# A change to a kernel

A Trainium2 kernel in raw Bass. Each change is traced through the code before it is run; then its result is given, and at the end why.

## The inputs

From the reference program:

~~~python
kernel_name = 'mk_audio_tower_d1_tok_audfeat768_r4_106b0e'
~~~

The reference program's inputs, by name, type and shape:

~~~text
x: float32 [16, 750, 192]
L0_attn_Wq: float32 [192, 192]
L0_attn_bq: float32 [192]
L0_attn_Wk: float32 [192, 192]
L0_attn_bk: float32 [192]
L0_attn_Wv: float32 [192, 192]
L0_attn_bv: float32 [192]
L0_attn_Wp: float32 [192, 192]
L0_attn_bp: float32 [192]
L0_ffn_weights_in: float32 [21, 192]
L0_ffn_weights_out: float32 [21, 192]
~~~

## The kernel

This version passes the check below. Parts that the changes do not touch are left out, as marked.

~~~python
import concourse.bass as bass
from concourse import mybir
from contextlib import ExitStack
def audio_tower_kernel(nc, x, Wq, bq, Wk, bk, Wv, bv, Wp, bp, W_in, W_out, out):
    F32, F32R = mybir.dt.float32, mybir.dt.float32r
    ALU = mybir.AluOpType
    ACT = mybir.ActivationFunctionType
    AX = mybir.AxisListType
    NBATCH, ROWS, D = x.shape
    SEGMENT, DILATION = 128, 2
    SEGTOK = SEGMENT // DILATION
    NTOK = -(-ROWS // SEGMENT) * SEGTOK
    P = 128
    NT = NTOK // P
    LAST = (ROWS - (NT - 1) * P * DILATION + DILATION - 1) // DILATION
    HD = 16
    HEADS = D // HD
    CH = D // 2
    GH = CH // HD
    NODES = W_in.shape[0]
    XD = D + NODES
    LEAVES = 32
    PAIRS = NBATCH // 2
    BANK = 512
    PAD = 256
    SCALE = float(D) ** -0.5
    EPS = 1e-5
    TREE_STEPS = 11
    A0 = 128
    B0 = D - A0
    CONSTANTS = 11
    STEPS_AT_END = 5.0
    ctx = ExitStack()
    with ctx:
        def sb(name, shape, dt=F32):
            return ctx.enter_context(nc.sbuf_tensor(name, shape, dt))
        def sem(name):
            return ctx.enter_context(nc.semaphore(name))
        ident = sb("ident", [P, P])
        head_mask = sb("head_mask", [CH, CH])
# ... lines 41 to 94 left out
        h2_ext = sb("h2_ext", [P, 2, NT, XD])
# ... lines 96 to 99 left out
        logits = sb("logits", [P, 2, NT, NODES])
        gelu = sb("gelu", [P, 2 * NT, NODES])
# ... lines 102 to 105 left out
        coef_split = sb("coef_split", [P, 2 * NT, 4 * LEAVES])
        coef_t = sb("coef_t", [P, 2, NT * P], F32R)
        result = sb("result", [P, 2 * NT, D])
        psum = ctx.enter_context(nc.psum_tensor("psum", [P, 8 * BANK], F32))
        def bank(b, n=1):
            return psum[:, b * BANK:(b + n) * BANK]
        def tiles_in(b, width):
            return bank(b, 2).rearrange("p (t c) -> p t c", c=PAD)[:, 0:NT, 0:width]
# ... lines 114 to 117 left out
        SW = P + NODES
        s_ps = bank(0)[:, 0:NT * SW].rearrange("p (t c) -> p t c", c=SW)
        coef_ps = [bank(b) for b in (6, 7)]
# ... lines 121 to 123 left out
        ffn_ps = bank(5, 3).rearrange("p (t c) -> p t c", c=PAD)[:, :, 0:D]
# ... lines 125 to 134 left out
        ident_built, const_built, tiles_cleared = sem("ident_built"), sem("const_built"), sem("tiles_cleared")
# ... lines 136 to 139 left out
        wp_router_done, setup_dve = sem("wp_router_done"), sem("setup_dve")
# ... lines 141 to 158 left out
        stats2_done, moments2_done, var2_done, rstd2_done, logits_done = (
            sem("stats2_done"), sem("moments2_done"), sem("var2_done"), sem("rstd2_done"), sem("logits_done"))
        gelu_done, coef_high_done, coef_done = sem("gelu_done"), sem("coef_high_done"), sem("coef_done")
        tree_step = sem("tree_step")
        coef_t_done, coef_t_copied, ffn_done, result_done = sem("coef_t_done"), sem("coef_t_copied"), sem("ffn_done"), sem("result_done")
        wait_passed = sem("wait_passed")
        stored = sem("stored")
        def wait(eng, semaphore, count):
            if not (isinstance(count, int) and count <= 0):
                eng.wait_ge(semaphore, count)
        def wait_first(eng, semaphore, count):
            eng.wait_ge(semaphore, count)
            eng.nop().then_inc(wait_passed, 1)
        def schedule(eng, slot, looped=PAIRS - 1):
            slot(None, None, (0, 0), None)
            slot(None, (0, 0), (0, 1), None)
            slot((0, 0), (0, 1), (1, 0), None)
            slot((0, 1), (1, 0), (1, 1), None)
            slot((1, 0), (1, 1), (2, 0), 0)
            slot((1, 1), (2, 0), (2, 1), None)
            with eng.Fori(2, looped) as j:
                slot((j, 0), (j, 1), (j + 1, 0), j - 1)
                slot((j, 1), (j + 1, 0), (j + 1, 1), None)
            for j in range(looped, PAIRS - 1):
                slot((j, 0), (j, 1), (j + 1, 0), j - 1)
                slot((j, 1), (j + 1, 0), (j + 1, 1), None)
            last = PAIRS - 1
            slot((last, 0), (last, 1), None, last - 1)
            slot((last, 1), None, None, None)
            slot(None, None, None, last)
        def number(batch):
            return 2 * batch[0] + batch[1]
        def ended_before(b, pair):
            if b is None:
                return None if pair is None else (PAIRS - 1, 1)
            if b[1] == 1:
                return b[0], 0
            return None if isinstance(b[0], int) and b[0] == 0 else (b[0] - 1, 1)
        def seg_half(s):
            return slice(s * SEGTOK, (s + 1) * SEGTOK)
        def is_ahead(batch):
            return batch[1] == 0 and not (isinstance(batch[0], int) and batch[0] == 0)
        def next_ahead(m):
            if m is None or m[1] == 0 or (isinstance(m[0], int) and m[0] == PAIRS - 1):
                return None
            return m[0] + 1, 0
        coef4 = coef_split[:, :, :].bitcast(F32R).rearrange("p t (s e l) -> p t s e l", e=2, l=LEAVES)
        coef4_f = coef_split[:, :, :].rearrange("p t (s e l) -> p t s e l", e=2, l=LEAVES)
        coef_twice = coef[:, :, :].unsqueeze(2).to_broadcast([P, 2 * NT, 2, LEAVES])
        block = ctx.enter_context(nc.Block())
        @block.sync
        def _(sp):
            def load_x(batch):
                j, p = batch
                rows = x[bass.ds(number(batch), 1), :, :].rearrange("a r c -> (a r) c")
                whole = rows[0:(NT - 1) * P * DILATION, :].rearrange("(t q s) c -> q t s c", q=P, s=DILATION)
                sp.dma_start(x_tok[p][:, 0:NT - 1, 0:D], whole[:, :, 0, :]).then_inc(x_loaded[p], 16)
                rest = rows[(NT - 1) * P * DILATION:ROWS, :].rearrange("(q s) c -> q s c", s=DILATION)
                sp.dma_start(x_tok[p][0:LAST, NT - 1, 0:D], rest[:, 0, :]).then_inc(x_loaded[p], 16)
            sp.dma_start(w_in[:, :], W_in).then_inc(w_in_loaded, 16)
            sp.wait_ge(tiles_cleared, 2)
            load_x((0, 0))
            sp.dma_start(wp_nat[:, :, :], Wp.rearrange("(h o) i -> o h i", h=2)).then_inc(wp_loaded, 16)
            for col, b in ((bp_col, bp), (bv_col, bv), (bk_col, bk)):
                sp.dma_start(col[:, :], b.rearrange("(g c) -> c g", g=2),
                             allow_slow_non_contiguous=True).then_inc(biases_loaded, 16)
            sp.dma_start(bp_row[0:1, 0:D], bp.rearrange("(a c) -> a c", a=1)).then_inc(biases_loaded, 16)
            load_x((0, 1))
            sp.wait_ge(tiles_cleared, 4)
            for part in (0, 32):
                sp.dma_start(bq_raw[part:part + 1, :], bq.rearrange("(a c) -> a c", a=1)).then_inc(biases_loaded, 16)
            first = NODES // 2
            for s in range(4):
                at = s * LEAVES
                sp.dma_start(w_out_raw[at:at + NODES - 1, :], W_out[1:NODES, :]).then_inc(w_out_loaded, 16)
                sp.dma_start(w_out_raw[at + NODES - 1:at + NODES - 1 + NODES - first, :],
                             W_out[NODES - 1:NODES, :].to_broadcast([NODES - first, D])).then_inc(w_out_loaded, 16)
            def store(pair):
                sp.wait_ge(result_done, pair + 1)
                dst = out[bass.ds(2 * pair, 2), :, :].rearrange("a (t q) c -> q (a t) c", q=P)
                sp.dma_start(dst, result[:, :, :]).then_inc(stored, 16)
            def slot(b, n, m, pair):
                if n is not None and not (isinstance(n[0], int) and n[0] + 1 >= PAIRS):
                    sp.wait_ge(h_done, number(n) + 1)
                    load_x((n[0] + 1, n[1]))
                if pair is not None:
                    store(pair)
            schedule(sp, slot, looped=PAIRS - 2)
            sp.wait_ge(stored, 16 * PAIRS)
        @block.gpsimd
        def _(pool):
            for i in range(2):
                nc.gpsimd.memset(x_tok[i][:, NT - 1, 0:D], 0.0).then_inc(tiles_cleared, 1)
            nc.gpsimd.memset(ident[:, :], 0.0).then_inc(const_built, 1)
            nc.gpsimd.memset(head_mask[:, :], float(HD) ** -0.5).then_inc(const_built, 1)
            pool.wait_ge(const_built, 2)
# ... lines 255 to 272 left out
            HALF = NODES // 2
            flat_logits = logits[:, :, :, :].rearrange("p b t n -> p (b t) n")
            def step(pair, k, instruction):
                instruction.then_inc(tree_step, 1)
                wait_first(pool, tree_step, TREE_STEPS * pair + k if isinstance(pair, int) else pair * TREE_STEPS + k)
            def twice(a):
                return a.unsqueeze(3).to_broadcast([P, 2 * NT, a.shape[2], 2])
            child = reach[:, :, 1:NODES].rearrange("p t (n c) -> p t n c", c=2)
            def tree_paths(pair):
                wait_first(pool, logits_done, 2 * pair + 2)
                nc.gpsimd.tensor_scalar(child[:, :, :, 1], flat_logits[:, :, 0:HALF], 0.0, None, ALU.is_gt)
                step(pair, 1, nc.gpsimd.tensor_scalar(child[:, :, :, 0], flat_logits[:, :, 0:HALF], 0.0, None, ALU.is_le))
                for k, (lo, hi) in enumerate(((3, 7), (7, 15), (15, NODES))):
                    kids = reach[:, :, lo:hi].rearrange("p t (n c) -> p t n c", c=2)
                    step(pair, 2 + k, nc.gpsimd.tensor_tensor(kids, kids, twice(reach[:, :, (lo - 1) // 2:(hi - 1) // 2]), ALU.mult))
                step(pair, 5, nc.gpsimd.tensor_tensor(tail1[:, :], reach[:, :, HALF], reach[:, :, 5], ALU.add))
                step(pair, 6, nc.gpsimd.tensor_tensor(tail2[:, :], tail1[:, :], reach[:, :, 6], ALU.add))
            def tree_coefficients(pair):
                pool.wait_ge(gelu_done, pair + 1)
                head = coef[:, :, 0:NODES - 1].rearrange("p t (n c) -> p t n c", c=2)
                step(pair, 7, nc.gpsimd.tensor_tensor(head, child, twice(gelu[:, :, 0:HALF]), ALU.mult))
                step(pair, 8, nc.gpsimd.tensor_tensor(reach[:, :, NODES - 1], reach[:, :, NODES - 1], tail2[:, :], ALU.add))
                step(pair, 9, nc.gpsimd.tensor_tensor(coef[:, :, NODES - 1:NODES - 1 + NODES - HALF], reach[:, :, HALF:NODES],
                                                      gelu[:, :, HALF:NODES], ALU.mult))
                step(pair, 10, nc.gpsimd.tensor_scalar(tail1[:, :], gelu[:, :, NODES - 1], STEPS_AT_END, None, ALU.mult))
                step(pair, 11, nc.gpsimd.tensor_tensor(coef[:, :, LEAVES - 2], coef[:, :, LEAVES - 2], tail1[:, :], ALU.add))
            def second_moments(b):
                wait_first(pool, moments2_done, NT * (number(b) + 1))
                nc.gpsimd.tensor_scalar(var2[:, :], moments2[:, :, 1], EPS, None, ALU.add).then_inc(var2_done, 1)
                pool.wait_ge(var2_done, number(b) + 1)
                nc.gpsimd.tensor_tensor(rstd2[:, :], var2[:, :], minus_half[:, :], ALU.pow).then_inc(rstd2_done, 1)
                pool.wait_ge(rstd2_done, number(b) + 1)
                wait(pool, gelu_done, b[0])
                nc.gpsimd.tensor_tensor(logits[:, b[1], :, :], h2_ext[:, b[1], :, D:XD],
                                        rstd2[:, :].unsqueeze(2).to_broadcast([P, NT, NODES]),
                                        ALU.mult).then_inc(logits_done, 1)
            def slot(b, n, m, pair):
                ended = ended_before(b, pair)
                if ended is not None:
                    second_moments(ended)
                if pair is not None:
                    tree_paths(pair)
                if pair is not None:
                    tree_coefficients(pair)
                if n is not None:
                    wait_first(pool, moments1_done, NT * (number(n) + 1))
                    nc.gpsimd.tensor_scalar(var1[:, :], moments1[:, :, 1], EPS, None, ALU.add).then_inc(var1_done, 1)
                    pool.wait_ge(var1_done, number(n) + 1)
                    nc.gpsimd.tensor_tensor(rstd1[:, :], var1[:, :], minus_half[:, :], ALU.pow).then_inc(rstd1_done, 1)
                if b is not None:
                    pool.wait_ge(q_rsum_done, number(b) + 1)
                    wait(pool, q_ch_done, 2 * number(b))
                    for g in range(2):
                        h = slice(g * CH, (g + 1) * CH)
                        nc.gpsimd.tensor_tensor(q_norm[:, :, h].rearrange("p t (h c) -> p t h c", c=HD),
                                                q_exp[:, :, h].rearrange("p t (h c) -> p t h c", c=HD),
                                                q_rsum[:, :, g * GH:(g + 1) * GH].unsqueeze(3).to_broadcast([P, NT, GH, HD]),
                                                ALU.mult).then_inc(q_norm_done, 1)
                if n is not None:
                    wait_first(pool, y_done, NT * (number(n) + 1))
                    nc.gpsimd.tensor_copy(y[:, :, D:2 * A0], y[:, :, A0:D]).then_inc(y_twice_done, 1)
            schedule(pool, slot)
        @block.scalar
        def _(act):
            for i, w in enumerate((Wq, Wv, Wk)):
                rows = w.rearrange("(h o) i -> o h i", h=2)
                act.dma_start(w_nat[:, i, :, 0:D], rows).then_inc(w_loaded, 16)
                act.dma_start(w_nat[:, i, :, D:2 * A0], rows[:, :, A0:D]).then_inc(w_loaded, 16)
            def copy_tokens(batch):
                for c in range(2):
                    act.wait_ge(x_ch_done, 2 * number(batch) + c + 1)
                    nc.scalar.activation(x_ch[:, c, :, 0:P],
                                         x_ch_ps[c][0:CH, 0:NT * P].rearrange("p (t c) -> p t c", c=P),
                                         ACT.Copy).then_inc(x_ch_copied, 1)
            def slot(b, n, m, pair):
                if b is not None:
                    for c in range(2):
                        act.wait_ge(yt_done, 2 * number(b) + c + 1)
                        nc.scalar.activation(yt[:, c, :], yt_ps[c][:, 0:NT * P], ACT.Copy).then_inc(yt_high_done, 1)
                if m is not None and not is_ahead(m):
                    copy_tokens(m)
                if n is None and m is not None:
                    act.wait_ge(w_transposed, 1)
                    for a in range(2):
                        nc.scalar.activation(w_hi[:, a, :].rearrange("p (m o) -> p m o", m=3), w_ps[:, a],
                                             ACT.Copy).then_inc(w_high_done, 1)
                if n is not None:
                    act.wait_ge(seg_rz_done, number(n) + 1)
                    for t in range(NT):
                        nc.scalar.activation(h_ext[n[1]][:, t, :], h_ps[:, t, 0:XD], ACT.Copy,
                                             scale=seg_rz[:, t:t + 1]).then_inc(h_copied, 1)
                if pair is not None:
                    act.wait_ge(logits_done, 2 * pair + 2)
                    nc.scalar.activation(gelu[:, :, :], logits[:, :, :, :].rearrange("p b t n -> p (b t) n"),
                                         ACT.Gelu).then_inc(gelu_done, 1)
                if b is not None:
                    act.wait_ge(k_shift_done, number(b) + 1)
                    for g in range(2):
                        nc.scalar.activation(k_exp[:, g, :], k_ps[g][0:CH, 0:NT * P], ACT.Exp,
                                             bias=k_shift[:, g:g + 1],
                                             accum_out=k_sum[:, g:g + 1]).then_inc(k_exp_done, 1)
                if b is not None:
                    act.wait_ge(q_shifted, NT * number(b) + 1)
                    nc.scalar.activation(v_tok[:, 0, :], qv_ps[:, 0, D:2 * D], ACT.Copy).then_inc(v_copied, 1)
                    def copy_values():
                        act.wait_ge(q_shifted, NT * (number(b) + 1))
                        nc.scalar.activation(v_tok[:, 1:NT, :], qv_ps[:, 1:NT, D:2 * D], ACT.Copy).then_inc(v_copied, 1)
                    if pair is not None:
                        copy_values()
                    act.wait_ge(k_tok_done, number(b) + 1)
                    nc.scalar.activation(k_tok[:, :, :].rearrange("p t (g c) -> p t g c", c=CH), k_tok_ps, ACT.Copy).then_inc(k_tok_copied, 1)
                    if pair is None:
                        copy_values()
                    nc.scalar.activation(q_exp[:, :, :], q_exp[:, :, :], ACT.Exp).then_inc(q_exp_done, 1)
                if pair is not None:
                    act.wait_ge(tree_step, TREE_STEPS * (pair + 1))
                    nc.scalar.activation(coef4[:, :, :, 0, :], coef_twice, ACT.Copy).then_inc(coef_high_done, 1)
                if b is not None:
                    for g in range(2):
                        act.wait_ge(q_ch_done, 2 * number(b) + g + 1)
                        nc.scalar.activation(q_ch[:, g, :], q_ch_ps[g][0:CH, 0:NT * P], ACT.Copy).then_inc(q_ch_copied, 1)
                if pair is not None:
                    for i in range(2):
                        act.wait_ge(coef_t_done, 2 * pair + i + 1)
                        nc.scalar.activation(coef_t[:, i, :], coef_ps[i][:, 0:NT * P], ACT.Copy).then_inc(coef_t_copied, 1)
                if m is not None:
                    act.wait_ge(s_shifted, 2 * (number(m) + 1))
                    nc.scalar.activation(seg_p[:, :, :], seg_p[:, :, :], ACT.Exp, scale=SCALE).then_inc(seg_exp_done, 1)
                if next_ahead(m) is not None:
                    copy_tokens(next_ahead(m))
                if m is not None:
                    if n is None:
                        act.wait_ge(const_built, CONSTANTS)
                    act.wait_ge(seg_pt_done, number(m) + 1)
                    for s in range(2):
                        h = seg_half(s)
                        nc.scalar.activation(seg_pt[h, :, h], seg_pt_ps[:, :, h], ACT.Copy).then_inc(seg_pt_copied, 1)
            schedule(act, slot, looped=PAIRS - 2)
        @block.vector
        def _(dve):
            steps = [0]
            def step(instruction):
                steps[0] += 1
                instruction.then_inc(setup_dve, 1)
                dve.wait_ge(setup_dve, steps[0])
# ... lines 418 to 425 left out
            def split_weights():
                for a in range(2):
                    dve.wait_ge(w_high_done, 2)
                    step(nc.vector.tensor_tensor(w_lo[:, a, :].rearrange("p (m o) -> p m o", m=3), w_ps[:, a],
                                                 w_hi[:, a, :].bitcast(F32).rearrange("p (m o) -> p m o", m=3), ALU.subtract))
            def extend_projection():
                dve.wait_ge(wp_transposed, 1)
                step(nc.vector.tensor_copy(wp_ext[:, :, 0:D], wp_ps))
                dve.wait_ge(wp_router_done, 1)
                step(nc.vector.tensor_copy(wp_ext[:, :, D:XD], wp_router_ps))
                dve.wait_ge(biases_loaded, 16 * 6)
                step(nc.vector.tensor_copy(bp_row[0:1, D:XD], bp_router_ps))
                for g in range(2):
                    step(nc.vector.tensor_scalar(bv_diag[:, g, :], head_mask[:, :], bv_col[:, g:g + 1], None, ALU.mult))
                nc.vector.nop().then_inc(wp_ready, 1)
            def finish_constants():
                step(nc.vector.tensor_copy(bq_round[:, :], bq_raw[:, :]))
                step(nc.vector.tensor_copy(bq_split[0:32, :], bq_round[0:32, :].bitcast(F32)))
                step(nc.vector.tensor_tensor(bq_split[32:64, :], bq_raw[32:64, :], bq_round[32:64, :].bitcast(F32), ALU.subtract))
                dve.wait_ge(m_const_done, 1)
                step(nc.vector.tensor_copy(m_const[:, :, :], m_const_ps))
                nc.vector.nop().then_inc(const_ready, 1)
                dve.wait_ge(w_out_loaded, 16 * 8)
                step(nc.vector.tensor_copy(w_out_round[:, :], w_out_raw[:, :]))
                step(nc.vector.tensor_copy(w_out_split[0:64, :], w_out_round[0:64, :].bitcast(F32)))
                step(nc.vector.tensor_tensor(w_out_split[64:P, :], w_out_raw[64:P, :], w_out_round[64:P, :].bitcast(F32), ALU.subtract))
                nc.vector.nop().then_inc(const_ready, 1)
            def by_head(a):
                return a.rearrange("p t (h c) -> p t h c", c=HD)
            def moments(source, stats, stats_done, result_, result_done_, count):
                for t in range(NT):
                    nc.vector.bn_stats(stats[:, t, :], source[:, t, 0:D]).then_inc(stats_done, 1)
                wait_first(dve, stats_done, NT * count)
                for t in range(NT):
                    nc.vector.bn_aggr(result_[:, t, :], stats[:, t, :]).then_inc(result_done_, 1)
            def slot(b, n, m, pair):
                nb = None if b is None else number(b)
                nn = None if n is None else number(n)
                nm = None if m is None else number(m)
                def add_residual(first, end):
                    dve.wait_ge(out_done, NT * nb + end)
                    nc.vector.tensor_tensor(h2_ext[:, b[1], first:end, :], out_ps[:, first:end, :], h_ext[b[1]][:, first:end, :],
                                            ALU.add).then_inc(h2_done, 1)
                def normalise():
                    dve.wait_ge(rstd1_done, nn + 1)
                    wait(dve, yt_done, 2 * nn)
                    for t in range(NT):
                        nc.vector.tensor_scalar(y[:, t, 0:D], h_ext[n[1]][:, t, 0:D], moments1[:, t, 0:1], rstd1[:, t:t + 1],
                                                ALU.subtract, ALU.mult).then_inc(y_done, 1)
                def shift_queries(t):
                    dve.wait_ge(qv_done, NT * nb + t + 1)
                    q_ps = qv_ps[:, t, 0:D].rearrange("p (h c) -> p h c", c=HD)
                    nc.vector.tensor_reduce(q_max[:, t, :], q_ps, AX.X, ALU.max).then_inc(q_max_done, 1)
                    dve.wait_ge(q_max_done, NT * nb + t + 1)
                    nc.vector.tensor_tensor(q_exp[:, t, :].rearrange("p (h c) -> p h c", c=HD), q_ps,
                                            q_max[:, t, :].unsqueeze(2).to_broadcast([P, HEADS, HD]),
                                            ALU.subtract).then_inc(q_shifted, 1)
# ... lines 483 to 496 left out
                if b is not None:
# ... lines 498 to 503 left out
                    dve.wait_ge(k_neg_done, nb + 1)
                    nc.vector.tensor_tensor(k_shift[:, :], k_neg[:, :], bk_col[:, :], ALU.add).then_inc(k_shift_done, 1)
                    wait(dve, q_norm_done, 2 * nb)
                    for t in range(NT):
                        shift_queries(t)
                if n is not None:
                    dve.wait_ge(h_copied, NT * (nn + 1))
                    moments(h_ext[n[1]], stats1, stats1_done, moments1, moments1_done, nn + 1)
                if b is not None:
                    dve.wait_ge(q_exp_done, nb + 1)
                    nc.vector.tensor_reduce(q_sum[:, :, :], by_head(q_exp[:, :, :]), AX.X, ALU.add).then_inc(q_sum_done, 1)
                    dve.wait_ge(q_sum_done, nb + 1)
                    nc.vector.reciprocal(q_rsum[:, :, :], q_sum[:, :, :]).then_inc(q_rsum_done, 1)
                    dve.wait_ge(kv_done, nb + 1)
                    nc.vector.tensor_tensor(kv[:, :, :], kv_ps, head_mask[:, :].unsqueeze(1).to_broadcast([CH, 2, CH]),
                                            ALU.mult).then_inc(kv_masked, 1)
                    nc.vector.reciprocal(k_rsum[:, :], k_sum[:, :]).then_inc(k_rsum_done, 1)
                if pair is not None:
                    dve.wait_ge(coef_high_done, pair + 1)
                    nc.vector.tensor_tensor(coef4[:, :, :, 1, :], coef_twice, coef4_f[:, :, :, 0, :],
                                            ALU.subtract).then_inc(coef_done, 1)
                if n is not None and pair is None:
                    normalise()
                if b is not None:
                    dve.wait_ge(mix_done, nb + 1)
                    dve.wait_ge(k_rsum_done, nb + 1)
                    for g in range(2):
                        nc.vector.scalar_tensor_tensor(mix[:, g, :], mix_ps[:, g, :], k_rsum[:, g:g + 1], m_const[:, g, :],
                                                       ALU.mult, ALU.add).then_inc(mix_ready, 1)
                if m is not None:
                    dve.wait_ge(s_done, NT * (nm + 1))
# ... lines 535 to 539 left out
                    for s in range(2):
                        h = seg_half(s)
                        nc.vector.tensor_tensor(seg_p[h, :, :], s_ps[h, :, h],
                                                s_max[h, :].unsqueeze(2).to_broadcast([SEGTOK, NT, SEGTOK]),
                                                ALU.subtract).then_inc(s_shifted, 1)
                if n is not None and pair is not None:
                    normalise()
                if pair is not None:
                    dve.wait_ge(ffn_done, pair + 1)
                    wait(dve, stored, pair * 16)
                    nc.vector.tensor_tensor(result[:, :, :], ffn_ps, h2_ext[:, :, :, 0:D].rearrange("p b t c -> p (b t) c"),
                                            ALU.add).then_inc(result_done, 1)
                if n is None and m is not None:
                    split_weights()
                    dve.wait_ge(const_built, CONSTANTS)
                if b is not None:
                    wait(dve, logits_done, nb - 1)
                    wait(dve, result_done, b[0])
                    add_residual(0, NT - 1)
                if b is not None:
                    add_residual(NT - 1, NT)
# ... lines 561 to 566 left out
        def _(pe):
# ... lines 568 to 572 left out
            def transpose_weights():
                pe.wait_ge(w_loaded, 16 * 6)
                for i in range(3):
                    for a in range(2):
                        for h in range(2):
                            last_ = nc.tensor.transpose(w_ps[:, a, i, h * CH:(h + 1) * CH],
                                                        w_nat[:, i, h, a * A0:(a + 1) * A0], ident[0:CH, 0:CH])
                last_.then_inc(w_transposed, 1)
# ... lines 581 to 596 left out
            def mix_biases():
                pe.wait_ge(wp_ready, 1)
                for g in range(2):
                    nc.tensor.matmul(m_const_ps[:, g, :], bv_diag[:, g, :], wp_ext[:, g, :], start=True, stop=False)
                    last_ = nc.tensor.matmul(m_const_ps[:, g, :], head_share[0:1, :], bp_row[0:1, :], start=False, stop=True)
                last_.then_inc(m_const_done, 1)
            HIGH_A, B_CHUNK, LOW_A = range(3)
            passes = [(HIGH_A, w_hi, 0), (HIGH_A, w_lo, 0), (LOW_A, w_hi, 0), (B_CHUNK, w_hi, 1), (B_CHUNK, w_lo, 1)]
            def transposes(out_, tiles, width):
                for t, tile in enumerate(tiles):
                    last_ = nc.tensor.transpose(out_[0:width, t * P:(t + 1) * P], tile, ident[:, :])
                return last_
            def slot(b, n, m, pair):
                nb = None if b is None else number(b)
                nn = None if n is None else number(n)
                nm = None if m is None else number(m)
                def keys(g):
                    for i, (c, w, a) in enumerate(passes):
                        if g == 0 and i == 0:
                            pe.wait_ge(yt_high_done, 2 * nb + 1)
                        if g == 0 and c == LOW_A:
                            pe.wait_ge(yt_low_done, 2 * nb + 1)
                        if g == 0 and c == B_CHUNK:
                            pe.wait_ge(yt_low_done, 2 * nb + 2)
                        at = 2 * D + g * CH
                        last_ = nc.tensor.matmul(k_ps[g][0:CH, 0:NT * P], w[:, a, at:at + CH], yt[:, c, :],
                                                 start=(i == 0), stop=(i == len(passes) - 1))
                    last_.then_inc(k_done, 1)
                def queries_and_values(t):
                    for i, (c, w, a) in enumerate(passes):
                        last_ = nc.tensor.matmul(qv_ps[:, t, 0:2 * D], yt[:, c, t * P:(t + 1) * P], w[:, a, 0:2 * D],
                                                 start=(i == 0), stop=(i == len(passes) - 1))
                        if i == 0:
                            nc.tensor.matmul(qv_ps[:, t, 0:D], ones_r[:, :], bq_split[:, :],
                                             start=False, stop=False, skip_group_check=True)
                    last_.then_inc(qv_done, 1)
                def token_transposes(batch):
                    pe.wait_ge(x_loaded[batch[1]], 32 * (batch[0] + 1))
                    for c in range(2):
                        transposes(x_ch_ps[c], [x_tok[batch[1]][:, t, c * CH:(c + 1) * CH] for t in range(NT)],
                                   CH).then_inc(x_ch_done, 1)
                def scores(t):
                    for c in range(2):
                        last_ = nc.tensor.matmul(s_ps[:, t, :], x_ch[:, c, t, 0:P], x_ch[:, c, t, :],
                                                 start=(c == 0), stop=(c == 1))
                    last_.then_inc(s_done, 1)
                def mixed(t):
                    for g in range(2):
                        last_ = nc.tensor.matmul(out_ps[:, t, :], q_ch[:, g, t * P:(t + 1) * P], mix[:, g, :],
                                                 start=(g == 0), stop=(g == 1))
                    last_.then_inc(out_done, 1)
                if b is not None:
                    pe.wait_ge(y_twice_done, nb + 1)
                    if isinstance(b[0], int) and nb == 0:
                        pe.wait_ge(const_ready, 1)
                    if b[1] == 1:
                        wait(pe, result_done, b[0])
                    transposes(yt_ps[0], [y[:, t, 0:A0] for t in range(NT)], P).then_inc(yt_done, 1)
                    if n is not None:
                        pe.wait_ge(seg_pt_copied, 2 * (nn + 1))
# ... lines 657 to 679 left out
                if m is not None:
                    if n is None:
                        pe.wait_ge(router_ready, 2)
                    pe.wait_ge(x_ch_copied, 2 * (nm + 1))
                    if pair is not None:
                        scores(0)
                if b is not None:
                    for g in range(2):
                        pe.wait_ge(k_exp_done, 2 * nb + g + 1)
                        for t in range(NT):
                            last_ = nc.tensor.transpose(k_tok_ps[:, t, g, :], k_exp[:, g, t * P:(t + 1) * P],
                                                        ident[0:CH, 0:CH])
                    last_.then_inc(k_tok_done, 1)
                if m is not None:
                    if pair is None:
                        scores(0)
                    scores(1)
                if b is not None:
                    pe.wait_ge(k_tok_copied, nb + 1)
# ... lines 699 to 704 left out
                    last_.then_inc(kv_done, 1)
                if m is not None:
                    scores(2)
                if b is not None:
                    pe.wait_ge(kv_masked, nb + 1)
                    for g in range(2):
                        last_ = nc.tensor.matmul(mix_ps[:, g, :], kv[:, g, :], wp_ext[:, g, :], start=True, stop=True)
# ... lines 712 to 715 left out
                ahead = next_ahead(m)
                if ahead is not None:
                    token_transposes(ahead)
                if pair is not None:
                    pe.wait_ge(coef_done, pair + 1)
                    for i in range(2):
                        transposes(coef_ps[i], [coef_split[:, i * NT + t, :] for t in range(NT)], P).then_inc(coef_t_done, 1)
                if b is not None:
                    pe.wait_ge(q_ch_copied, 2 * (nb + 1))
                    pe.wait_ge(mix_ready, 2 * (nb + 1))
                    if n is not None:
                        pe.wait_ge(h_copied, NT * (nn + 1))
                    mixed(0)
                if pair is not None:
                    pe.wait_ge(coef_t_copied, 2 * pair + 2)
                    if isinstance(pair, int) and pair == 0:
                        pe.wait_ge(const_ready, 2)
# ... lines 733 to 748 left out
                    last_.then_inc(seg_pt_done, 1)
                if b is not None:
                    mixed(2)
            schedule(pe, slot, looped=PAIRS - 2)
    return nc
_INS = ["x", "L0_attn_Wq", "L0_attn_bq", "L0_attn_Wk", "L0_attn_bk", "L0_attn_Wv", "L0_attn_bv", "L0_attn_Wp",
        "L0_attn_bp", "L0_ffn_weights_in", "L0_ffn_weights_out"]
def kernel(**inputs):
# ... lines 757 to 762 left out
    for name in _INS:
        a = _np.ascontiguousarray(inputs[name])
        arrays[f"in_{name}_dram"] = a
        args.append(nc.dram_tensor(f"in_{name}_dram", a.shape, _mybir.dt.from_np(a.dtype), kind="ExternalInput").ap())
    batches, rows, width = inputs["x"].shape
    tokens = -(-rows // 128) * 64
    args.append(nc.dram_tensor("out_0_dram", (batches, tokens, width), _mybir.dt.float32, kind="ExternalOutput").ap())
# ... lines 770 to 773 left out
~~~

## The check

Each version is built for the chip and then run in the instruction-level simulator with its race detector on. The run must end, and the outputs must be finite and agree with the reference within bounds. A version can fail by a data race, a semaphore race, a deadlock, NaN or inf, wrong values, a read of memory that it has not written, or a refusal by the build. The simulator fills memory that was never written with NaN and refuses most reads of bytes that still belong to an earlier tile. The race detector takes semaphore waits and drains, with what follows from them, as order. Queue order serves between TensorE's matmuls and transposes, except in the row-tile case below; on another engine it does not order a compute instruction's write after an earlier compute instruction's read, whatever the distance. It also counts as data races, when nothing orders them, two engines on one PSUM bank and 32-partition quadrant, reads included; two matmuls from different row tiles of one tiling mode into one bank and quadrant; and two Pool instructions in which different Q7 cores both read or both write the same 16 partitions, the cores being counted from each operand's start partition. A wait on an engine's compute instruction covers its earlier compute instructions. Most reads of SBUF or PSUM bytes last written under another tensor's name are refused, padding included.

## Change 1, to the kernel above

~~~diff
--- before.py
+++ after.py
@@ -162,6 +162,7 @@
         tree_step = sem("tree_step")
         coef_t_done, coef_t_copied, ffn_done, result_done = sem("coef_t_done"), sem("coef_t_copied"), sem("ffn_done"), sem("result_done")
         wait_passed = sem("wait_passed")
+        result_staged = sem("result_staged")
         stored = sem("stored")
         def wait(eng, semaphore, count):
             if not (isinstance(count, int) and count <= 0):
@@ -175,17 +176,21 @@
             slot((0, 0), (0, 1), (1, 0), None)
             slot((0, 1), (1, 0), (1, 1), None)
             slot((1, 0), (1, 1), (2, 0), 0)
-            slot((1, 1), (2, 0), (2, 1), None)
+            slot((1, 1), (2, 0), (2, 1), 0)
             with eng.Fori(2, looped) as j:
                 slot((j, 0), (j, 1), (j + 1, 0), j - 1)
-                slot((j, 1), (j + 1, 0), (j + 1, 1), None)
+                slot((j, 1), (j + 1, 0), (j + 1, 1), j - 1)
             for j in range(looped, PAIRS - 1):
                 slot((j, 0), (j, 1), (j + 1, 0), j - 1)
-                slot((j, 1), (j + 1, 0), (j + 1, 1), None)
+                slot((j, 1), (j + 1, 0), (j + 1, 1), j - 1)
             last = PAIRS - 1
             slot((last, 0), (last, 1), None, last - 1)
-            slot((last, 1), None, None, None)
+            slot((last, 1), None, None, last - 1)
             slot(None, None, None, last)
+        def stages(b, pair):
+            tree = pair if b is None or b[1] == 0 else None
+            products = pair if b is None or b[1] == 1 else None
+            return tree, products
         def number(batch):
             return 2 * batch[0] + batch[1]
         def ended_before(b, pair):
@@ -197,11 +202,9 @@
         def seg_half(s):
             return slice(s * SEGTOK, (s + 1) * SEGTOK)
         def is_ahead(batch):
-            return batch[1] == 0 and not (isinstance(batch[0], int) and batch[0] == 0)
+            return batch[1] == 1
         def next_ahead(m):
-            if m is None or m[1] == 0 or (isinstance(m[0], int) and m[0] == PAIRS - 1):
-                return None
-            return m[0] + 1, 0
+            return None if m is None or m[1] == 1 else (m[0], 1)
         coef4 = coef_split[:, :, :].bitcast(F32R).rearrange("p t (s e l) -> p t s e l", e=2, l=LEAVES)
         coef4_f = coef_split[:, :, :].rearrange("p t (s e l) -> p t s e l", e=2, l=LEAVES)
         coef_twice = coef[:, :, :].unsqueeze(2).to_broadcast([P, 2 * NT, 2, LEAVES])
@@ -234,14 +237,14 @@
                 sp.dma_start(w_out_raw[at + NODES - 1:at + NODES - 1 + NODES - first, :],
                              W_out[NODES - 1:NODES, :].to_broadcast([NODES - first, D])).then_inc(w_out_loaded, 16)
             def store(pair):
-                sp.wait_ge(result_done, pair + 1)
+                sp.wait_ge(result_done, 2 * (pair + 1))
                 dst = out[bass.ds(2 * pair, 2), :, :].rearrange("a (t q) c -> q (a t) c", q=P)
                 sp.dma_start(dst, result[:, :, :]).then_inc(stored, 16)
             def slot(b, n, m, pair):
                 if n is not None and not (isinstance(n[0], int) and n[0] + 1 >= PAIRS):
                     sp.wait_ge(h_done, number(n) + 1)
                     load_x((n[0] + 1, n[1]))
-                if pair is not None:
+                if stages(b, pair)[1] is not None:
                     store(pair)
             schedule(sp, slot, looped=PAIRS - 2)
             sp.wait_ge(stored, 16 * PAIRS)
@@ -289,6 +292,7 @@
                 step(pair, 6, nc.gpsimd.tensor_tensor(tail2[:, :], tail1[:, :], reach[:, :, 6], ALU.add))
             def tree_coefficients(pair):
                 pool.wait_ge(gelu_done, pair + 1)
+                wait(pool, coef_done, pair)
                 head = coef[:, :, 0:NODES - 1].rearrange("p t (n c) -> p t n c", c=2)
                 step(pair, 7, nc.gpsimd.tensor_tensor(head, child, twice(gelu[:, :, 0:HALF]), ALU.mult))
                 step(pair, 8, nc.gpsimd.tensor_tensor(reach[:, :, NODES - 1], reach[:, :, NODES - 1], tail2[:, :], ALU.add))
@@ -310,10 +314,12 @@
                 ended = ended_before(b, pair)
                 if ended is not None:
                     second_moments(ended)
-                if pair is not None:
-                    tree_paths(pair)
-                if pair is not None:
-                    tree_coefficients(pair)
+                tree, _ = stages(b, pair)
+                if tree is not None:
+                    tree_paths(tree)
+                    if not (isinstance(tree, int) and tree == 0):
+                        wait_first(pool, stored, 16 * tree)
+                    nc.gpsimd.tensor_copy(result[:, 0:NT, :], h2_ext[:, 0, :, 0:D]).then_inc(result_staged, 1)
                 if n is not None:
                     wait_first(pool, moments1_done, NT * (number(n) + 1))
                     nc.gpsimd.tensor_scalar(var1[:, :], moments1[:, :, 1], EPS, None, ALU.add).then_inc(var1_done, 1)
@@ -331,6 +337,8 @@
                 if n is not None:
                     wait_first(pool, y_done, NT * (number(n) + 1))
                     nc.gpsimd.tensor_copy(y[:, :, D:2 * A0], y[:, :, A0:D]).then_inc(y_twice_done, 1)
+                if tree is not None:
+                    tree_coefficients(tree)
             schedule(pool, slot)
         @block.scalar
         def _(act):
@@ -345,6 +353,7 @@
                                          x_ch_ps[c][0:CH, 0:NT * P].rearrange("p (t c) -> p t c", c=P),
                                          ACT.Copy).then_inc(x_ch_copied, 1)
             def slot(b, n, m, pair):
+                tree, products = stages(b, pair)
                 if b is not None:
                     for c in range(2):
                         act.wait_ge(yt_done, 2 * number(b) + c + 1)
@@ -361,10 +370,9 @@
                     for t in range(NT):
                         nc.scalar.activation(h_ext[n[1]][:, t, :], h_ps[:, t, 0:XD], ACT.Copy,
                                              scale=seg_rz[:, t:t + 1]).then_inc(h_copied, 1)
-                if pair is not None:
-                    act.wait_ge(logits_done, 2 * pair + 2)
-                    nc.scalar.activation(gelu[:, :, :], logits[:, :, :, :].rearrange("p b t n -> p (b t) n"),
-                                         ACT.Gelu).then_inc(gelu_done, 1)
+                if products is not None:
+                    act.wait_ge(tree_step, TREE_STEPS * (pair + 1))
+                    nc.scalar.activation(coef4[:, :, :, 0, :], coef_twice, ACT.Copy).then_inc(coef_high_done, 1)
                 if b is not None:
                     act.wait_ge(k_shift_done, number(b) + 1)
                     for g in range(2):
@@ -377,21 +385,19 @@
                     def copy_values():
                         act.wait_ge(q_shifted, NT * (number(b) + 1))
                         nc.scalar.activation(v_tok[:, 1:NT, :], qv_ps[:, 1:NT, D:2 * D], ACT.Copy).then_inc(v_copied, 1)
-                    if pair is not None:
-                        copy_values()
                     act.wait_ge(k_tok_done, number(b) + 1)
                     nc.scalar.activation(k_tok[:, :, :].rearrange("p t (g c) -> p t g c", c=CH), k_tok_ps, ACT.Copy).then_inc(k_tok_copied, 1)
-                    if pair is None:
-                        copy_values()
+                    copy_values()
                     nc.scalar.activation(q_exp[:, :, :], q_exp[:, :, :], ACT.Exp).then_inc(q_exp_done, 1)
-                if pair is not None:
-                    act.wait_ge(tree_step, TREE_STEPS * (pair + 1))
-                    nc.scalar.activation(coef4[:, :, :, 0, :], coef_twice, ACT.Copy).then_inc(coef_high_done, 1)
+                if tree is not None:
+                    act.wait_ge(logits_done, 2 * pair + 2)
+                    nc.scalar.activation(gelu[:, :, :], logits[:, :, :, :].rearrange("p b t n -> p (b t) n"),
+                                         ACT.Gelu).then_inc(gelu_done, 1)
                 if b is not None:
                     for g in range(2):
                         act.wait_ge(q_ch_done, 2 * number(b) + g + 1)
                         nc.scalar.activation(q_ch[:, g, :], q_ch_ps[g][0:CH, 0:NT * P], ACT.Copy).then_inc(q_ch_copied, 1)
-                if pair is not None:
+                if products is not None:
                     for i in range(2):
                         act.wait_ge(coef_t_done, 2 * pair + i + 1)
                         nc.scalar.activation(coef_t[:, i, :], coef_ps[i][:, 0:NT * P], ACT.Copy).then_inc(coef_t_copied, 1)
@@ -407,7 +413,7 @@
                     for s in range(2):
                         h = seg_half(s)
                         nc.scalar.activation(seg_pt[h, :, h], seg_pt_ps[:, :, h], ACT.Copy).then_inc(seg_pt_copied, 1)
-            schedule(act, slot, looped=PAIRS - 2)
+            schedule(act, slot)
         @block.vector
         def _(dve):
             steps = [0]
@@ -461,6 +467,7 @@
             def slot(b, n, m, pair):
                 nb = None if b is None else number(b)
                 nn = None if n is None else number(n)
+                _, products = stages(b, pair)
                 nm = None if m is None else number(m)
                 def add_residual(first, end):
                     dve.wait_ge(out_done, NT * nb + end)
@@ -509,6 +516,10 @@
                 if n is not None:
                     dve.wait_ge(h_copied, NT * (nn + 1))
                     moments(h_ext[n[1]], stats1, stats1_done, moments1, moments1_done, nn + 1)
+                if products is not None:
+                    dve.wait_ge(coef_high_done, pair + 1)
+                    nc.vector.tensor_tensor(coef4[:, :, :, 1, :], coef_twice, coef4_f[:, :, :, 0, :],
+                                            ALU.subtract).then_inc(coef_done, 1)
                 if b is not None:
                     dve.wait_ge(q_exp_done, nb + 1)
                     nc.vector.tensor_reduce(q_sum[:, :, :], by_head(q_exp[:, :, :]), AX.X, ALU.add).then_inc(q_sum_done, 1)
@@ -518,11 +529,7 @@
                     nc.vector.tensor_tensor(kv[:, :, :], kv_ps, head_mask[:, :].unsqueeze(1).to_broadcast([CH, 2, CH]),
                                             ALU.mult).then_inc(kv_masked, 1)
                     nc.vector.reciprocal(k_rsum[:, :], k_sum[:, :]).then_inc(k_rsum_done, 1)
-                if pair is not None:
-                    dve.wait_ge(coef_high_done, pair + 1)
-                    nc.vector.tensor_tensor(coef4[:, :, :, 1, :], coef_twice, coef4_f[:, :, :, 0, :],
-                                            ALU.subtract).then_inc(coef_done, 1)
-                if n is not None and pair is None:
+                if n is not None and products is None:
                     normalise()
                 if b is not None:
                     dve.wait_ge(mix_done, nb + 1)
@@ -542,19 +549,20 @@
                         nc.vector.tensor_tensor(seg_p[h, :, :], s_ps[h, :, h],
                                                 s_max[h, :].unsqueeze(2).to_broadcast([SEGTOK, NT, SEGTOK]),
                                                 ALU.subtract).then_inc(s_shifted, 1)
-                if n is not None and pair is not None:
+                if n is not None and products is not None:
                     normalise()
-                if pair is not None:
+                if products is not None:
                     dve.wait_ge(ffn_done, pair + 1)
-                    wait(dve, stored, pair * 16)
-                    nc.vector.tensor_tensor(result[:, :, :], ffn_ps, h2_ext[:, :, :, 0:D].rearrange("p b t c -> p (b t) c"),
+                    dve.wait_ge(result_staged, pair + 1)
+                    nc.vector.tensor_tensor(result[:, 0:NT, :], ffn_ps[:, 0:NT], result[:, 0:NT, :], ALU.add).then_inc(result_done, 1)
+                    nc.vector.tensor_tensor(result[:, NT:2 * NT, :], ffn_ps[:, NT:2 * NT], h2_ext[:, 1, :, 0:D],
                                             ALU.add).then_inc(result_done, 1)
-                if n is None and m is not None:
-                    split_weights()
-                    dve.wait_ge(const_built, CONSTANTS)
                 if b is not None:
                     wait(dve, logits_done, nb - 1)
-                    wait(dve, result_done, b[0])
+                    if b[1] == 0:
+                        wait(dve, result_staged, b[0])
+                    else:
+                        wait(dve, result_done, 2 * b[0])
                     add_residual(0, NT - 1)
                 if b is not None:
                     add_residual(NT - 1, NT)
@@ -609,6 +617,7 @@
             def slot(b, n, m, pair):
                 nb = None if b is None else number(b)
                 nn = None if n is None else number(n)
+                _, products = stages(b, pair)
                 nm = None if m is None else number(m)
                 def keys(g):
                     for i, (c, w, a) in enumerate(passes):
@@ -649,8 +658,8 @@
                     pe.wait_ge(y_twice_done, nb + 1)
                     if isinstance(b[0], int) and nb == 0:
                         pe.wait_ge(const_ready, 1)
-                    if b[1] == 1:
-                        wait(pe, result_done, b[0])
+                    if b[1] == 0:
+                        wait(pe, result_done, 2 * (b[0] - 1))
                     transposes(yt_ps[0], [y[:, t, 0:A0] for t in range(NT)], P).then_inc(yt_done, 1)
                     if n is not None:
                         pe.wait_ge(seg_pt_copied, 2 * (nn + 1))
@@ -681,8 +690,6 @@
                     if n is None:
                         pe.wait_ge(router_ready, 2)
                     pe.wait_ge(x_ch_copied, 2 * (nm + 1))
-                    if pair is not None:
-                        scores(0)
                 if b is not None:
                     for g in range(2):
                         pe.wait_ge(k_exp_done, 2 * nb + g + 1)
@@ -691,8 +698,7 @@
                                                         ident[0:CH, 0:CH])
                     last_.then_inc(k_tok_done, 1)
                 if m is not None:
-                    if pair is None:
-                        scores(0)
+                    scores(0)
                     scores(1)
                 if b is not None:
                     pe.wait_ge(k_tok_copied, nb + 1)
@@ -705,6 +711,10 @@
                     last_.then_inc(kv_done, 1)
                 if m is not None:
                     scores(2)
+                if products is not None:
+                    pe.wait_ge(coef_done, pair + 1)
+                    for i in range(2):
+                        transposes(coef_ps[i], [coef_split[:, i * NT + t, :] for t in range(NT)], P).then_inc(coef_t_done, 1)
                 if b is not None:
                     pe.wait_ge(kv_masked, nb + 1)
                     for g in range(2):
@@ -716,17 +726,13 @@
                 ahead = next_ahead(m)
                 if ahead is not None:
                     token_transposes(ahead)
-                if pair is not None:
-                    pe.wait_ge(coef_done, pair + 1)
-                    for i in range(2):
-                        transposes(coef_ps[i], [coef_split[:, i * NT + t, :] for t in range(NT)], P).then_inc(coef_t_done, 1)
                 if b is not None:
                     pe.wait_ge(q_ch_copied, 2 * (nb + 1))
                     pe.wait_ge(mix_ready, 2 * (nb + 1))
                     if n is not None:
                         pe.wait_ge(h_copied, NT * (nn + 1))
                     mixed(0)
-                if pair is not None:
+                if products is not None:
                     pe.wait_ge(coef_t_copied, 2 * pair + 2)
                     if isinstance(pair, int) and pair == 0:
                         pe.wait_ge(const_ready, 2)
@@ -749,7 +755,7 @@
                     last_.then_inc(seg_pt_done, 1)
                 if b is not None:
                     mixed(2)
-            schedule(pe, slot, looped=PAIRS - 2)
+            schedule(pe, slot)
     return nc
 _INS = ["x", "L0_attn_Wq", "L0_attn_bq", "L0_attn_Wk", "L0_attn_bk", "L0_attn_Wv", "L0_attn_bv", "L0_attn_Wp",
         "L0_attn_bp", "L0_ffn_weights_in", "L0_ffn_weights_out"]
~~~

### Trace

1. The hunks, in order.
- Semaphores: `result_staged` is added.
- `schedule`: the slots with `b[1] == 1` now carry a pair. `stages` derives `tree` and `products` from it.
- `is_ahead`/`next_ahead`: the token transposes done ahead now serve batch (j,1) instead of (j+1,0).
- sync: `store` waits for `result_done` at `2 * (pair + 1)` and runs only for `products`.
- gpsimd: `wait(pool, coef_done, pair)` is added. Pool copies half of `h2_ext` into `result`. `tree_coefficients` moves to the end of the slot.
- scalar: the `coef4` high copy moves ahead of the Gelu. `copy_values` has one place. The schedule uses the default `looped`.
- vector: the `coef4` low half moves up. The result add is split in two. `split_weights()` and the `const_built` wait are deleted. The guards of `add_residual` change.
- tensor: the `result_done` wait moves to `b[1] == 0`, `scores(0)` has one place, the coefficient transposes (banks 6 and 7) move up, and the schedule uses the default `looped`.

2. Schedule by hand. `slot((1,0),(1,1),(2,0),0)` gives tree = 0 and products = None. `slot((1,1),(2,0),(2,1),0)` gives tree = None and products = 0. A middle trip gives `(j,0)` tree j-1 and `(j,1)` products j-1. The final `slot(None,None,None,last)` gives tree = last and products = last, because `b is None` satisfies both conditions. The engines' different `looped` values only unroll different trips of the same sequence, so the order of slots agrees.

3. Result counts. DVE increments `result_done` twice per pair, on the two adds. The store of pair 0 waits for 2, and that of pair k waits for 2(k+1). The guard before `add_residual` at b = (1,1) asks for `result_done` >= 2. The pair 0 adds of that same slot stand earlier in DVE program order, so it is met. At b = (1,0) it asks for `result_staged` >= 1. Pool issues that copy in the (1,0) slot after `tree_paths`, which needs only `logits_done` 2. That closes.

4. Staging operand. `nc.gpsimd.tensor_copy(result[:, 0:NT, :], h2_ext[:, 0, :, 0:D])` has SBUF on both sides, so Pool may run it. At tree = 0 there is no older store. At tree = k the wait is `stored` >= 16k, which is the completion of stores 0 to k-1. DVE waits for `result_staged` >= pair + 1 before adding. The two halves are written after the store is known to be complete, directly or through `result_staged`. That closes.

5. Coefficient buffers. Pool overwrites `coef` for pair k after `wait(pool, coef_done, pair)`. The DVE subtraction of pair k-1 increments that semaphore, and it itself waited for the Act copy through `coef_high_done`. Both readers are covered, so this closes.

6. Is the order Gelu, tree, coefficients kept on Act? In trip (j,0) Act runs only the Gelu. Pool then takes `tree_step` to 11(pair+1), and in (j,1) Act waits for that count. This is satisfied.
In the last slot both stages are active. Act first meets `act.wait_ge(tree_step, TREE_STEPS * (pair + 1))` under `if products is not None`. The Gelu stands later, under `if tree is not None`.
Pool runs `tree_paths(last)`, six steps, so `tree_step` = 11·last + 6. It then stops at `pool.wait_ge(gelu_done, pair + 1)`. Only Act's Gelu raises that semaphore, and Act wants 11·last + 11. Neither advances, so the last slot deadlocks on every schedule if the run reaches it.

7. What went with the deleted block in DVE? The first slot (None, None, (0,0), None) is the only one with `n is None and m is not None`. It used to call `split_weights()`, whose `step(nc.vector.tensor_tensor(w_lo[:, a, :]...` writes `w_lo`. The diff adds no other call. The hunk offsets (6, 7, 11, 7, 8 and so on) add up, so no hunk is missing.
Could an unchanged omitted line call it? The passing version would then have split the weights twice. `kernel`, `project_router` and parts of `slot` are partly left out. The printed lines contain the definition and no call.

8. Who reads `w_lo`? `passes = [(HIGH_A, w_hi, 0), (HIGH_A, w_lo, 0), ...]` is used by `keys` and `queries_and_values`, beginning with b = (0,0), the third slot. `w_hi` is still written by Act after `w_transposed`. On the printed lines `w_lo` is never written, so its bytes are the simulator's NaN fill. The matmuls of each group that take `w_lo` (`start=False`) read those bytes for `k_ps` and `qv_ps`. `k_ps` and `qv_ps` feed `k_exp`, `q_exp`, `v_tok`, the mix and the outputs. Does a wait stop PE before that? The printed `const_ready` wait is served by `finish_constants`, which does not need the split. Whether an omitted PE wait counts `setup_dve` is not visible.

9. The deleted `dve.wait_ge(const_built, CONSTANTS)` also ordered DVE reads of `head_mask` after Pool's construction. `bv_diag` in `extend_projection` reads it. The call sites and the remaining waits are left out, so a race there is possible but not shown. In later slots `normalise` waits for `rstd1_done`, which covers Pool's earlier instructions.

10. PSUM in the moved transposes. `coef_ps` in banks 6 and 7 is written after `coef_done`, read by Act, and then `ffn_ps` reuses banks 5 to 7. The `result_done` wait is now `2 * (b[0] - 1)` at b[1] == 0. At b = (2,0) it asks for 2, the adds of pair 0, which DVE did in slot (1,1). That is consistent. The other users of these banks are partly left out.

11. Weighing. Two faults follow from the printed lines. The unwritten `w_lo` is consumed in the third slot, as soon as b = (0,0) projects its queries and keys. The cycle between `tree_step` and `gelu_done` comes only in the very last slot. The unwritten `w_lo` is met far earlier and a check on the way would report it. If it is let through until the end, the hang is what shows. The `head_mask` race is only possible. The forecast is NaN from the missing low half of the weights, with the deadlock as the close alternative.

Verdict before the run: it produces NaN or inf (chance of passing: 2 in 100).

### Result

The version failed with a data race.

~~~text
RaceCondition: Single-core race (core 0)
READ(head_mask) without proper synchronization with prior op WRITE(head_mask) which is Pool instruction #14, but this READ is only synchronized with Pool instructions through #12.
Prior Instruction I-168 :  PL TensorScalarAffineSelect wait:S[const_built]>=3 out=[dt.float32@head_mask_set:[[96, 96], [1, 96]]] in=[R[Pool_zero], dt.float32@head_mask_set:[[96, 96], [1, 96]]] base=15 pattern=[[16, 6], [0, 16]] channel_multiplier=-1 compare_op=AluOpType.is_ge fill_value=nan  update:S[const_built]++1
Current Instruction I-944 : DVE TensorScalarPtr wait:S[setup_dve]>=5 out=[dt.float32@bv_diag_set:[[192, 96], [1, 96]]] in=[dt.float32@head_mask_set:[[96, 96], [1, 96]], dt.float32@bv_col_set:[[2, 96], [1, 1]]] op0=AluOpType.mult reverse0=False op1=AluOpType.bypass reverse1=False apply_transpose=False is_tensor_scalar_addr=False is_scalar_tensor_tensor=False is_tensor_tensor_scan=False negate_second_output=False  update:S[setup_dve]++1
~~~

## Trying a fix

Step 9 names this race: DVE I-944 reads `head_mask` for `bv_diag`, ordered only through Pool #12, while Pool #14 writes it. The deleted `dve.wait_ge(const_built, CONSTANTS)` must return, with `split_weights()` from step 7. Step 6's `gelu_done` cycle in the last slot is mended too.

~~~diff
--- before.py
+++ after.py
@@ -371,5 +371,11 @@
                         nc.scalar.activation(h_ext[n[1]][:, t, :], h_ps[:, t, 0:XD], ACT.Copy,
                                              scale=seg_rz[:, t:t + 1]).then_inc(h_copied, 1)
+                def activate_logits():
+                    act.wait_ge(logits_done, 2 * pair + 2)
+                    nc.scalar.activation(gelu[:, :, :], logits[:, :, :, :].rearrange("p b t n -> p (b t) n"),
+                                         ACT.Gelu).then_inc(gelu_done, 1)
                 if products is not None:
+                    if tree is not None:
+                        activate_logits()
                     act.wait_ge(tree_step, TREE_STEPS * (pair + 1))
                     nc.scalar.activation(coef4[:, :, :, 0, :], coef_twice, ACT.Copy).then_inc(coef_high_done, 1)
@@ -390,8 +396,6 @@
                     copy_values()
                     nc.scalar.activation(q_exp[:, :, :], q_exp[:, :, :], ACT.Exp).then_inc(q_exp_done, 1)
-                if tree is not None:
-                    act.wait_ge(logits_done, 2 * pair + 2)
-                    nc.scalar.activation(gelu[:, :, :], logits[:, :, :, :].rearrange("p b t n -> p (b t) n"),
-                                         ACT.Gelu).then_inc(gelu_done, 1)
+                if tree is not None and products is None:
+                    activate_logits()
                 if b is not None:
                     for g in range(2):
@@ -558,4 +562,7 @@
                     nc.vector.tensor_tensor(result[:, NT:2 * NT, :], ffn_ps[:, NT:2 * NT], h2_ext[:, 1, :, 0:D],
                                             ALU.add).then_inc(result_done, 1)
+                if n is None and m is not None:
+                    split_weights()
+                    dve.wait_ge(const_built, CONSTANTS)
                 if b is not None:
                     wait(dve, logits_done, nb - 1)
~~~

The restored wait covers all constants before the likely later call of `extend_projection`, and `w_lo` is written again. In the last slot the Gelu now precedes the wait for 11 tree steps, so Pool can finish; other slots keep their order. The main risk is PSUM: banks 6 and 7 are written earlier, and the first slot now transposes tokens ahead while `w_ps` may still be read. Left-out bank assignments decide that, but passing seems more likely than not. Chance of passing: 70 in 100.

The patched version passed the check.

The run confirms that the patched version passes, on the simulator and not on a chip. The returned `dve.wait_ge(const_built, CONSTANTS)` cures the race by ordering DVE behind Pool's constants, as before the change. The hunks were not run apart, so the `w_lo` and Gelu mends are not proven singly. The PSUM risk rested on left-out lines and did not show. The call of `extend_projection` also stands on left-out lines, so that it comes after the restored wait is inferred from the passing run. The deletion of the `split_weights()` block is taken back, and in the last slot the Gelu stands ahead of the high copy; the rest of the change stays.

## Why change 1 failed

A read needs synchronisation with another engine's write before it. The Trainium skill's architecture page says that engines run in parallel and synchronise through semaphores. Before the change, the constants wait in the vector engine's first slot gave that order; `setup_dve` counts DVE's own steps and cannot. A chip is exposed to a half-built mask in `bv_diag`, depending on timing (not run).

The trace in hindsight. Step 9 named the deleted wait, `head_mask` and `bv_diag`, but left the race as "possible". Step 11 ranked the NaN from `w_lo` first because it was "met far earlier" than the deadlock. Neither step ordered the race against the NaN.

The printed code orders them. PE at b = (0,0) stops at `pe.wait_ge(const_ready, 1)`. `finish_constants` raises `const_ready` after `dve.wait_ge(m_const_done, 1)`, and `mix_biases` raises `m_const_done` only after `pe.wait_ge(wp_ready, 1)`. `extend_projection` raises `wp_ready` after its `bv_diag` steps. So the read of `head_mask` comes before the projections that use `w_lo`. Step 8 looked at the `const_ready` wait, but only for whether it needs the split. Step 1 says too much of the schedule: `slot((0, 1), (1, 0), (1, 1), None)` has `b[1] == 1` and still carries no pair. The forecast does not rest on that.

Steps 7 and 8 are right that `w_lo` loses its writer on the printed lines; the failing run stopped before reaching that. Step 6's deadlock also follows from the printed lines: Act wants 11·last + 11 while Pool halts at 11·last + 6. No run showed it either. The patched version removes both: it restores the split, and in the last slot it issues the Gelu before the wait on `tree_step`.

To carry over. When a block that holds a helper call and a cross-engine wait is deleted, list every later access that the wait ordered, look for another wait that still orders it, and list what the helper wrote. Then rank the faults by following the semaphore chain from one consumer to the other.
